# A change to a kernel

A Trainium2 kernel in raw Bass. Each change is traced through the code before it is run; then its result is given, and at the end why.

## The inputs

From the reference program:

~~~python
kernel_name = 'mk_gps_d1_gnn_r8_b8b90d'
~~~

The reference program's inputs, by name, type and shape:

~~~text
x: float32 [6250, 256]
src: int32 [206250]
dst: int32 [206250]
edge_weight: float32 [206250]
L0_gnn_W6: float32 [256, 256]
L0_gnn_b6: float32 [256]
L0_gnn_W7: float32 [256, 256]
L0_gnn_b7: float32 [256]
L0_gnn_Wp: float32 [256, 256]
L0_gnn_bp: float32 [256]
L0_mix_wq: float32 [256, 256]
L0_mix_wk: float32 [256, 256]
L0_mix_wv: float32 [256, 256]
L0_mix_wo: float32 [256, 256]
L0_mix_bo: float32 [256]
L0_mix_ln_k_g: float32 [64]
L0_mix_ln_k_b: float32 [64]
L0_mix_ln_v_g: float32 [64]
L0_mix_ln_v_b: float32 [64]
L0_ffn_Wr: float32 [256, 8]
L0_ffn_br: float32 [8]
L0_ffn_W1: float32 [8, 256, 512]
L0_ffn_b1: float32 [8, 512]
L0_ffn_W2: float32 [8, 512, 256]
L0_ffn_b2: float32 [8, 256]
L0_ffn_gamma: float32 [256]
L0_ffn_beta: float32 [256]
~~~

## The kernel

This version passes the check below. Parts that the changes do not touch are left out, as marked.

~~~python
import concourse.bass as bass
from concourse import mybir
from contextlib import ExitStack
N = 6250
D = 256
E = 206250
NE = 8
F = 512
CAPACITY = 977.0
P = 128
W = 32
QT = 4
R = 125
NT = N // R
HI = -(-N // P)
AW = max(HI * P, N + W)
# ... lines 17 to 23 stand in the diff
PD = 14
RT = 7
HR = NT * RT
ZB = 96
SL = 64
CR = 1000
SP_ = 2 * SL + P
RQ = 6
TW = 258
# ... lines 33 to 35 left out
CHUNKS = [(c, min(4, NT - c)) for c in range(0, NT, 4)]
NC = len(CHUNKS)
# ... lines 38 to 40 left out
DB = 8
NA = 5
GW = 16
RG = -(-T // GW)
RB = 2
# ... lines 46 to 52 stand in the diff
AP_ = NT * P
BATCHES = [(t, min(DB, T - t)) for t in range(0, T, DB)]
BUILD_AT = {}
for _d in range(ND):
    for _t in range(KT):
        BUILD_AT.setdefault(_d * PD + _t * PD // KT, []).append(_d * KT + _t)
MULT_AT = {}
for _d in range(ND):
# ... lines 61 to 98 stand in the diff
        s = max(s, ready_step((i + 1) * R))
        at[s] = i
# ... lines 101 to 113 left out
        at = ready_step((CHUNKS[c][0] + CHUNKS[c][1]) * R)
# ... lines 115 to 117 left out
    at = ready_step((CHUNKS[NC - 2][0] + CHUNKS[NC - 2][1]) * R)
    plan += [(at, [seg]) for seg in a[:4]]
    a = a[4:]
    at = ready_step(N)
# ... lines 122 to 124 left out
    for at, segs in plan:
# ... lines 126 to 129 left out
STREAM_AT = stream_steps()
STEPS1 = max(STREAM_AT) + 1
Y_STEPS = 3 * NT + 1
# ... lines 133 to 140 stand in the diff
fp32 = mybir.dt.float32
i32 = mybir.dt.int32
# ... lines 143 to 151 stand in the diff
def gnn_block(nc, srcT, srcR, dstT, dstR, dstO, wO, wT, x, W6, b6, W7, b7, Wp, bp, wkvT, woT, wq, bo, lng, lnb,
              Wr, br, W1, b1, W2, b2, gamma, beta, need, out):
    ctx = ExitStack()
    with ctx:
        def sb(name, shape, dt=fp32):
            return ctx.enter_context(nc.sbuf_tensor(name, shape, dt))
        def dram(name, shape, dt=fp32):
            return nc.dram_tensor(name, shape, dt, kind="Internal").ap()
        def sem(name):
            return ctx.enter_context(nc.semaphore(name))
        t1 = dram("t1", [N, TW])
# ... lines 163 to 171 left out
        src = sb("src", [P, T], i32)
        srcf = src[:, :].bitcast(fp32)
        rel = sb("rel", [P, T])
        wn = sb("wn", [P, T])
        accb = sb("accb", [P, 3 * (CR + SP_)])
        acc = accb[:, 0:2 * (CR + SP_)].rearrange("p (h n) -> p h n", h=2)
        degr = accb[0:1, 2 * (CR + SP_):3 * (CR + SP_)]
        xb = sb("xb", [P, NT * XC])
        X = xb[:, :].rearrange("p (t c) -> p t c", c=XC)
        ab = sb("ab", [P, 2 * AP_ + 8])
        A = [ab[0:R, k * AP_:(k + 1) * AP_].rearrange("p (h c) -> p h c", c=P) for k in range(2)]
        A1 = [ab[0:R, k * AP_ + 1:(k + 1) * AP_ + 1].rearrange("p (h c) -> p h c", c=P) for k in range(2)]
        ringb = sb("ringb", [P, RQ * QT * TW])
        msg = ringb[:, :].rearrange("p (s c) -> p s c", c=TW)
        Sb = sb("Sb", [P, 3, QT, W])
        Eq = sb("Eq", [P, 2, QT, W])
        wn4 = sb("wn4", [P, 2, QT])
        mbuf = sb("mbuf", [P, 2056])
# ... lines 190 to 196 stand in the diff
        Lb = mlb[:, 2 * MLS * HR:2 * MLS * (HR + R)].rearrange("p (s c) -> p s c", c=R)
        iof = sb("iof", [P, max(HR, P)])
        pidx = sb("pidx", [P, 1])
        ident = sb("ident", [P, P])
        fold = sb("fold", [P, W])
        ones = sb("ones", [P, P])
# ... lines 203 to 218 left out
        xt = kvb[:, 0:2 * D].rearrange("p (k d) -> p k d", d=D)
        xT = kvb[:, 2 * D:2 * D + 4 * R].rearrange("p (k h c) -> p k h c", k=2, h=2)
        kvs = kvb[:, 4 * D:6 * D]
# ... lines 222 to 226 left out
        mv = sb("mv", [P, 2, LNB, 2])
# ... lines 228 to 234 stand in the diff
        rt = sb("rt", [1, 16, NE])
        rti = rt[0:1, 13, 0:2].bitcast(i32)
# ... lines 237 to 250 left out
        dT = ringb[:, 0:T].bitcast(i32)
# ... lines 252 to 259 left out
        hot_hi = hotb[:, :, DB * R:DB * (R + NT)].rearrange("p r (j c) -> p r j c", j=DB)
# ... lines 261 to 275 stand in the diff
        dOx = dOf.bitcast(i32)
        wOx = mbuf[0:RG, 0:GW * P + 2]
# ... lines 278 to 286 left out
        bdt = ab[:, AP_:AP_ + D].rearrange("p (h c) -> p h c", h=2)
# ... lines 288 to 297 left out
        F2 = ring(ab, 2 * 8 * 4 * R, RF)
# ... lines 299 to 306 stand in the diff
            return ap[i * R:(i + 1) * R, 0:D]
# ... lines 308 to 314 stand in the diff
        s_dig, s_pc, s_st = (sem(k) for k in ("s_dig", "s_pc", "s_st"))
        s_hh, s_hl, s_wa, s_wp, s_dm = (sem(k) for k in ("s_hh", "s_hl", "s_wa", "s_wp", "s_dm"))
        s_nv, s_nsq, s_nx = (sem(k) for k in ("s_nv", "s_nsq", "s_nx"))
        s_qb, s_rel = sem("s_qb"), sem("s_rel")
        s_dcp, s_dsum, s_rsd, s_flag = (sem(k) for k in ("s_dcp", "s_dsum", "s_rsd", "s_flag"))
        s_g = [sem(f"s_g{i}") for i in range(RQ)]
        s_eq, s_S, s_mm, s_cp, s_tr, s_add, s_dad, s_pass = (
            sem(k) for k in ("s_eq", "s_S", "s_mm", "s_cp", "s_tr", "s_add", "s_dad", "s_pass"))
        s_xs, s_M, s_L, s_az, s_bld, s_ev, s_r0, s_mul, s_lc, s_tc = (
            sem(k) for k in ("s_xs", "s_M", "s_L", "s_az", "s_bld", "s_ev", "s_r0", "s_mul", "s_lc", "s_tc"))
# ... lines 325 to 329 left out
        l_t2 = [sem("l_t2_0"), sem("l_t2_1")]
        l_xr, l_w2, l_rdi, l_rb = (sem(k) for k in ("l_xr", "l_w2", "l_rdi", "l_rb"))
        l_ap = [sem(f"l_ap{k}") for k in range(5)]
        s_bd, s_mp, s_ma = sem("s_bd"), sem("s_mp"), sem("s_ma")
        l_yx, l_y = [sem("l_yx0"), sem("l_yx1")], [sem("l_y0"), sem("l_y1")]
        s_yad, s_ybo = sem("s_yad"), sem("s_ybo")
# ... lines 336 to 351 left out
        def loads_of(n, parity):
            return (n + 1 - parity) // 2
# ... lines 354 to 371 left out
        def slot_of(t):
            s = next(at for at, b in BUILD_AT.items() if t in b)
            return s % 2 * MLS + BUILD_AT[s].index(t)
        def r0_before(t):
            return t - -(-t // KT)
        def pe_program(e):
# ... lines 378 to 396 left out
            def kv(s):
                n = s - FIRST
                i, ph = divmod(n, 5)
                k = i % 2
# ... lines 401 to 408 stand in the diff
                if ph == 0:
                    e.wait_ge(l_kx[k], 16 * loads_of(i + 1, k))
# ... lines 411 to 424 left out
            def hidden(i, s, slowly):
# ... lines 426 to 430 left out
                if not slowly:
# ... lines 432 to 434 left out
                    e.matmul(PS[4][0:R, P - 2:P - 1], degr[:, c0:c0 + R], ones[0:1, 0:1], start=True, stop=True)
                for h in range(2):
# ... lines 437 to 472 stand in the diff
# ... lines 473 to 496 left out
            def sums(L, s):
# ... lines 498 to 501 left out
                if s in FIN_AT:
                    dense_turn(L, FIN_AT[s])
                for t in b[:1]:
# ... lines 505 to 512 stand in the diff
# ... lines 513 to 626 left out
            with e.If(flag != 0):
# ... lines 628 to 633 stand in the diff
# ... lines 634 to 684 left out
        def dve_program(e):
# ... lines 686 to 704 left out
            def norm_x(n):
                b, ph = divmod(n, 9)
                k = b % 2
                if n < 0 or b >= NB:
                    return
                if ph == 0:
                    e.wait_ge(l_x[k], 16 * loads_of(b + 1, k))
                    for t in range(LNB):
                        e.bn_stats(st[0:R, k, t, :], X[0:R, LNB * b + t, 0:D]).then_inc(s_nv, 1)
                if ph == 1:
                    e.wait_ge(s_nv, 13 * b + 5)
                    for t in range(LNB):
                        e.bn_aggr(mv[0:R, k, t, :], st[0:R, k, t, :]).then_inc(s_nv, 1)
                if ph == 3:
                    e.wait_ge(s_nsq, b + 1)
                    e.reciprocal(rs[0:R, k, :], rs[0:R, k, :]).then_inc(s_nv, 1)
                if ph == 4:
                    e.wait_ge(s_nv, 13 * b + 11)
                    e.tensor_tensor(mv[0:R, k, :, 0], mv[0:R, k, :, 0], rs[0:R, k, :], ALU.mult).then_inc(s_nv, 1)
# ... lines 724 to 736 stand in the diff
            tc = tq[:, 0:ND]
            def tile_bounds(n):
                if n == 0:
                    e.wait_ge(l_dR, 16)
# ... lines 741 to 759 stand in the diff
                    e.wait_ge(s_qb, 7)
                    e.scalar_tensor_tensor(rel[:, TS:T], hi_f[:, TS:T], float(RT), rel[:, TS:T], ALU.mult,
                                           ALU.add).then_inc(s_qb, 1)
                if n == 14:
                    e.wait_ge(s_qb, 8)
                    e.tensor_copy(srcf[:, TS:T], lo_f[:, TS:T]).then_inc(s_rel, 1)
# ... lines 766 to 779 stand in the diff
            def worst(k, ap):
                e.tensor_reduce(sv[0:1, k:k + 1], ap, AX.X, ALU.max).then_inc(s_st, 1)
            def checks(n):
# ... lines 783 to 786 left out
                if n == 21:
                    e.wait_ge(s_qb, 16)
                    worst(0, tq)
# ... lines 790 to 796 stand in the diff
                    worst(1, tq)
# ... lines 798 to 804 stand in the diff
                    worst(2, tq)
                    worst(9, tt2[:, 0:ND])
# ... lines 807 to 813 stand in the diff
                    worst(3, tc)
# ... lines 815 to 833 stand in the diff
# ... lines 834 to 836 left out
                e.tensor_tensor(hot_hi[:, r, 0:n, :], iof[:, 0:NT].unsqueeze(1).to_broadcast([P, n, NT]),
# ... lines 838 to 847 stand in the diff
# ... lines 848 to 921 left out
            def hidden(i, slowly):
# ... lines 923 to 935 left out
                e.memset(acc[:, :, c0:c0 + R], 0.0).then_inc(s_hz, 1)
                e.memset(degr[:, c0:c0 + R], 0.0).then_inc(s_hz, 1)
# ... lines 938 to 952 stand in the diff
                                rel[:, QT * j:QT * j + QT].unsqueeze(2).to_broadcast([P, QT, W]),
                                ALU.is_equal).then_inc(s_eq, 1)
            def weigh_S(L, j):
                qi, slot = L * NQ + j, j % RQ
                if L == 0:
                    e.wait_ge(s_g[slot], 64 * (j // RQ + 1))
                    e.tensor_tensor(wn4[:, j % 2, :], wn[:, QT * j:QT * j + QT], msg[:, slot * QT:slot * QT + QT, D + 1],
                                    ALU.mult).then_inc(s_eq, 1)
                    e.wait_ge(s_eq, 2 * j + 2)
                    by = wn4[:, j % 2, :]
                else:
                    e.wait_ge(s_eq, 2 * NQ + j + 1)
                    by = wn[:, QT * j:QT * j + QT]
                if qi >= 3:
                    e.wait_ge(s_mm, qi - 2)
                e.tensor_tensor(Sb[:, qi % 3, :, :], Eq[:, j % 2, :, :], by.unsqueeze(2).to_broadcast([P, QT, W]),
                                ALU.mult).then_inc(s_S, 1)
            def settled_window():
# ... lines 971 to 992 stand in the diff
                e.tensor_tensor(o, o, PS[3][:, 0:2 * P].rearrange("p (h c) -> p h c", h=2), ALU.add).then_inc(s_add, 1)
# ... lines 994 to 999 left out
            def hots(s):
                b = BUILD_AT.get(s)
                if not b:
                    return
                if builds_before(s - 1):
                    e.wait_ge(s_bld, builds_before(s - 1))
                n, o, c0 = len(b), s % 2 * MLS, TS + b[0]
                e.tensor_tensor(Mb[:, o:o + n, :], iof[:, 0:HR].unsqueeze(1).to_broadcast([P, n, HR]),
                                rel[:, c0:c0 + n].unsqueeze(2).to_broadcast([P, n, HR]), ALU.is_equal).then_inc(s_M, 1)
                for k in range(n):
                    e.tensor_scalar(Lb[:, o + k, :], iof[:, 0:R], srcf[:, c0 + k:c0 + k + 1], wn[:, c0 + k:c0 + k + 1],
                                    ALU.is_equal, ALU.mult).then_inc(s_L, 1)
            def first_column(t):
                d, k = divmod(t, KT)
                if k == 0:
                    if d >= 2:
# ... lines 1016 to 1029 stand in the diff
                e.sem_clear(w_v)
            def slow_tile(L, col, rows):
# ... lines 1032 to 1096 left out
            with e.If(flag != 0):
# ... lines 1098 to 1100 left out
                for s in range(STEPS0):
                    if s - 1 in HID_AT:
                        hidden(HID_AT[s - 1], True)
# ... lines 1104 to 1130 stand in the diff
            e.wait_ge(l_as[1], 16 * loads_of(ND, 1))
            e.memset(bdt[:, :, :], 0.0).then_inc(s_bd, 1)
# ... lines 1133 to 1139 stand in the diff
            e.wait_ge(s_bd, 6)
            def side_y(n):
# ... lines 1142 to 1144 left out
                    return
# ... lines 1146 to 1151 stand in the diff
            def stream(c, seg, slowly):
# ... lines 1153 to 1203 left out
            with e.If(flag != 0):
                slow_sums(1)
                e.tensor_copy(slow[:, 9:10], iof[:, 0:1]).then_inc(s_pass, 1)
                for s in range(STEPS1):
                    side_y(s - FIRST)
# ... lines 1209 to 1224 stand in the diff
                e.tensor_copy(slow[:, 9:10], iof[:, 0:1]).then_inc(s_pass, 1)
            done = [0]
# ... lines 1227 to 1316 left out
        def act_program(e):
            e.wait_ge(l_w, 16)
            e.wait_ge(s_const, 8)
            def norm_x(n):
                b, ph = divmod(n, 9)
                k = b % 2
                if n < 0 or b >= NB:
                    return
                if ph == 1:
                    e.wait_ge(s_nv, 13 * b + 10)
                    e.activation(rs[0:R, k, :], mv[0:R, k, :, 1], ACT.Sqrt, bias=eps5[0:R, :]).then_inc(s_nsq, 1)
                for t in {6: (0, 1), 7: (2, 3), 8: (4,)}.get(ph, ()):
                    if t == 0:
                        e.wait_ge(s_nv, 13 * b + 13)
                    row = X[0:R, LNB * b + t, 0:D]
                    e.activation(row, row, ACT.Identity, bias=mv[0:R, k, t, 0:1], scale=rs[0:R, k, t:t + 1]).then_inc(s_nx, 1)
            for c, (t0, n) in enumerate(BATCHES):
                r = c % RD
                e.wait_ge(s_hh, c + 1)
# ... lines 1336 to 1342 stand in the diff
            e.wait_ge(s_flag, 1)
            flag = e.value_load(flg[0:1, 0:1], min_val=0, max_val=1)
# ... lines 1345 to 1366 left out
            def hidden(i, slowly):
                row = hid[0:R, i % 2, :]
                e.wait_ge(s_hadd, i + 1)
                if slowly:
# ... lines 1371 to 1382 stand in the diff
                if L * ND + d >= 1:
                    e.wait_ge(s_tc, L * ND + d)
                e.activation(agd[:, 0:wd], PS[3][:, 0:wd], ACT.Copy).then_inc(s_lc, 1)
# ... lines 1386 to 1407 stand in the diff
# ... lines 1408 to 1429 left out
            with e.If(flag != 0):
# ... lines 1431 to 1438 left out
                for s in range(STEPS0):
                    if s - 1 in HID_AT:
                        hidden(HID_AT[s - 1], True)
# ... lines 1442 to 1449 stand in the diff
# ... lines 1450 to 1490 left out
            with e.If(flag != 0):
# ... lines 1492 to 1494 left out
                for s in range(STEPS1):
                    side_y(s - FIRST)
                    for c, seg in STREAM_AT.get(s, ()):
# ... lines 1498 to 1505 stand in the diff
                    if s + 1 in FIN_AT:
                        lift_chunk(1, FIN_AT[s + 1])
# ... lines 1508 to 1523 left out
        def pool_program(e):
# ... lines 1525 to 1535 left out
            def neighbours(n):
                m, a_ = divmod(n, 4)
                if n < 0 or m > 3:
                    return
                o, w_ = 512 * a_, 512 + (m in (0, 3) and a_ == 3)
                if n == 0:
                    e.wait_ge(s_dig, 9)
                    e.wait_ge(s_qb, 2)
                if a_ == 0 and m:
                    e.wait_ge(s_pc, n)
                if m == 0:
                    e.tensor_tensor(diff[:, o:o + w_], dOf[:, o + 1:o + w_ + 1], dOf[:, o:o + w_], ALU.subtract).then_inc(s_pc, 1)
                if m == 1:
                    e.tensor_tensor(prod[:, o:o + w_], diff[:, o:o + w_], diff[:, o + 1:o + w_ + 1], ALU.mult).then_inc(s_pc, 1)
                if m == 2:
                    e.tensor_tensor(psq[:, o:o + w_], prod[:, o:o + w_], prod[:, o:o + w_], ALU.mult).then_inc(s_pc, 1)
                if m == 3:
                    e.tensor_tensor(pair[:, o:o + w_], wOx[:, o:o + w_], wOx[:, o + 1:o + w_ + 1], ALU.add).then_inc(s_pc, 1)
            for c, (t0, n) in enumerate(BATCHES):
                if n > NA:
                    e.wait_ge(s_hh, c + 1)
# ... lines 1557 to 1565 stand in the diff
            e.wait_ge(s_dm, len(BATCHES))
# ... lines 1567 to 1589 left out
        def sp_program(e):
            e.dma_start(src[:, :], srcT).then_inc(l_src, 16)
            e.dma_start(wn[:, :], wT).then_inc(l_w, 16)
            for b in range(2):
# ... lines 1594 to 1602 stand in the diff
            e.dma_start(LNG, lng.rearrange("a d -> (a d)").partition_broadcast(P)).then_inc(l_wts, 16)
            e.dma_start(LNB_, lnb.rearrange("a d -> (a d)").partition_broadcast(P)).then_inc(l_wts, 16)
# ... lines 1605 to 1649 left out
            for s in range(STEPS0):
# ... lines 1651 to 1655 left out
                if s - 1 in HID_AT:
                    i = HID_AT[s - 1]
                    e.wait_ge(s_hrl, i + 1)
                    e.dma_start(tile_rows(t2, i), hid[0:R, i % 2, :]).then_inc(l_t2[i % 2], 16)
# ... lines 1660 to 1665 stand in the diff
                e.dma_start(X[0:R, NT // 5 * p:NT // 5 * (p + 1), 0:D],
                            t2[N // 5 * p:N // 5 * (p + 1), :].rearrange("(t p) d -> p t d", p=R)).then_inc(l_xr, 16)
# ... lines 1668 to 1671 left out
# ... lines 1672 to 1688 stand in the diff
# ... lines 1689 to 1830 left out
~~~

## The check

Each version is built for the chip and then run in the instruction-level simulator with its race detector on. The run must end, and the outputs must be finite and agree with the reference within bounds. A version can fail by a data race, a semaphore race, a deadlock, NaN or inf, wrong values, a read of memory that it has not written, or a refusal by the build. The simulator fills memory that was never written with NaN and refuses most reads of bytes that still belong to an earlier tile.

## Change 1, to the kernel above

~~~diff
--- before.py
+++ after.py
@@ -17,7 +17,11 @@
 TR = -(-E // P)
 ND = 18
 KT = 30
-NQ = -(-(TR - KT * ND) // QT)
+GR = 6
+GT = GR * QT
+NG = -(-(TR - KT * ND) // GT)
+NQ = NG * GR
+NR = NG * QT
 T = KT * ND + QT * NQ
 TS = QT * NQ
 TD = KT * ND
@@ -46,7 +50,6 @@
 CW = 4 * D
 RF = 3
 FIRST = 6
-NG = 10
 MLS = 3
 HK = R + 2 * NT
 XC = D + 1
@@ -61,38 +64,44 @@
     for _k in range(NT):
         MULT_AT.setdefault((_d + 1) * PD + _k * PD // NT, []).append((_d, _k))
 FIN_AT = {(d + 2) * PD: d for d in range(ND)}
-JD = [(d + 2) * PD - 3 for d in range(ND)]
-assert JD[-1] <= NQ and max(len(b) for b in BUILD_AT.values()) <= MLS
+JD = [((d + 2) * PD - 3) // GR for d in range(ND)]
+assert JD[-1] <= NG and max(len(b) for b in BUILD_AT.values()) <= MLS
 ORDER = []
-for _j in range(NQ + 1):
+for _j in range(NG + 1):
     ORDER += [("c", d) for d in range(ND) if JD[d] == _j]
-    if _j < NQ:
-        ORDER.append(("q", _j))
+    if _j < NG:
+        ORDER.append(("g", _j))
 FIRST_TILE = {}
 _t = 0
 for _u in ORDER:
     FIRST_TILE[_u] = _t
-    _t += QT if _u[0] == "q" else KT
+    _t += GT if _u[0] == "g" else KT
 assert _t == T
-UNITS = [("q", j) for j in range(NQ)] + [("c", d) for d in range(ND)]
-COLUMNS = [FIRST_TILE[u] + k for u in UNITS for k in range(QT if u[0] == "q" else KT)]
-LO_MIN = {u: int(FIRST_TILE[u] * P * N / E) - SL for u in UNITS}
-LO_MAX = {u: LO_MIN[u] + 2 * SL for u in UNITS}
-ORIGIN = {u: max(LO_MIN[u], 0) // CR * CR for u in UNITS}
-LAST = max(NQ - 1, max(FIN_AT))
+for _g in range(NG):
+    for _j in range(QT):
+        FIRST_TILE["r", QT * _g + _j] = FIRST_TILE["g", _g] + GR * _j
+COLUMNS = [FIRST_TILE["r", QT * g + j] + r for g in range(NG) for r in range(GR) for j in range(QT)]
+COLUMNS += [FIRST_TILE["c", d] + k for d in range(ND) for k in range(KT)]
+PARTS = [("r", j) for j in range(NR)] + [("c", d) for d in range(ND)]
+LO_MIN = {u: int(FIRST_TILE[u] * P * N / E) - SL for u in PARTS}
+LO_MAX = {u: LO_MIN[u] + 2 * SL for u in PARTS}
+ORIGIN = {u: max(LO_MIN[u], 0) // CR * CR for u in PARTS}
+ADD_AT = {(g + 1) * GR + 1: g for g in range(NG)}
+LAST = max(max(ADD_AT), max(FIN_AT))
 ADDED = []
 for _s in range(LAST + 1):
     if _s in FIN_AT:
         ADDED.append((_s, ("c", FIN_AT[_s])))
-    if _s < NQ:
-        ADDED.append((_s, ("q", _s)))
+    if _s in ADD_AT:
+        ADDED += [(_s, ("r", QT * ADD_AT[_s] + j)) for j in range(QT)]
 ADD_NO = {u: k for k, (_, u) in enumerate(ADDED)}
 ADD_STEP = {u: s for s, u in ADDED}
 NU = len(ADDED)
+assert NU == len(PARTS)
 def adds_before(s):
     return sum(1 for at, _ in ADDED if at < s)
 def ready_step(rows):
-    return 1 + max(ADD_STEP[u] for u in UNITS if LO_MIN[u] < rows)
+    return 1 + max(ADD_STEP[u] for u in PARTS if LO_MIN[u] < rows)
 def hidden_steps():
     at, s = {}, 0
     for i in range(NT):
@@ -133,8 +142,8 @@
 assert FIRST + Y_STEPS <= STEPS1
 _freed = {i: s for s, i in HID_AT.items()}
 _freed1 = {c: s for s, segs in STREAM_AT.items() for c, k in segs if k == "relu1"}
-for _u in UNITS:
-    _low = min(LO_MAX[_u] + (W if _u[0] == "q" else P), N) - CR
+for _u in PARTS:
+    _low = min(LO_MAX[_u] + (W if _u[0] == "r" else P), N) - CR
     assert LO_MAX[_u] + P - ORIGIN[_u] <= CR + SP_
     assert all(_freed[i] < ADD_STEP[_u] for i in range(NT) if i * R < _low), _u
     assert all(_freed1[c] < ADD_STEP[_u] for c in range(NC) if CHUNKS[c][0] * R < _low), _u
@@ -143,9 +152,9 @@
 ALU = mybir.AluOpType
 ACT = mybir.ActivationFunctionType
 AX = mybir.AxisListType
-N_NEED = 3 * (NQ + ND) + 16
+N_NEED = 3 * (NR + ND) + 16
 def limits():
-    rows = [[f(u) for u in UNITS] for f in (LO_MIN.get, LO_MAX.get, ORIGIN.get)]
+    rows = [[f(u) for u in PARTS] for f in (LO_MIN.get, LO_MAX.get, ORIGIN.get)]
     return rows[0] + rows[1] + rows[2] + [
         W - 0.5, 0.5, 0.5, 0.5, 0.5, RT - 0.5, 0.5, RT - 0.5, P - RT + 0.5, 0.5 - (ZB - RT), 0.5, -1e-4, 0.0, -1e-20,
         1e15, 0.0]
@@ -190,7 +199,7 @@
         hid = mbuf[:, 0:2 * D].rearrange("p (k d) -> p k d", d=D)
         yo = mbuf[:, 2 * D:4 * D].rearrange("p (k d) -> p k d", d=D)
         msb = mbuf[:, 4 * D:6 * D].rearrange("p (k d) -> p k d", d=D)
-        ag = mbuf[:, 6 * D:6 * D + 2 * XC].rearrange("p (k c) -> p k c", c=XC)
+        ag = mbuf[:, 6 * D:6 * D + XC]
         agd = sb("agd", [P, XC])
         mlb = sb("mlb", [P, 2 * MLS * (HR + R)])
         Mb = mlb[:, 0:2 * MLS * HR].rearrange("p (s c) -> p s c", c=HR)
@@ -228,7 +237,7 @@
         rs = sb("rs", [P, 2, LNB])
         cs = sb("cs", [P, 2, NC])
         csum = rdi_[:, NT + 2:NT + 4]
-        tbq = sb("tbq", [1, NQ], i32)
+        tbq = sb("tbq", [1, NR], i32)
         tbc = sb("tbc", [1, ND], i32)
         tbt = sb("tbt", [1, TD], i32)
         flg = sb("flg", [1, 1], i32)
@@ -261,15 +270,15 @@
         hot_w = hotb[:, :, DB * (R + NT):DB * HK].rearrange("p r (j c) -> p r j c", j=DB)
         mins = ab[:, HOT:HOT + RG * GW]
         maxs = ab[0:1, HOT + RG * GW:HOT + 2 * RG * GW]
-        U = NQ + ND
+        U = NR + ND
         lomin, lomax, org, thr = (need_[:, k:k + n] for k, n in ((0, U), (U, U), (2 * U, U), (3 * U, 16)))
-        qlo = mlb[:, 0:NQ]
-        clo = mlb[:, NQ:NQ + ND]
-        qhi = mlb[0:1, U:U + NQ]
-        tq = mlb[0:1, U + NQ:U + 2 * NQ]
-        tt = mlb[0:1, U + 2 * NQ:U + 2 * NQ + TD]
-        tt2 = mlb[0:1, U + 2 * NQ + TD:U + 2 * NQ + 2 * TD]
-        TQ_ = U + 2 * NQ + 2 * TD
+        qlo = mlb[:, 0:NR]
+        clo = mlb[:, NR:NR + ND]
+        qhi = mlb[0:1, U:U + NR]
+        tq = mlb[0:1, U + NR:U + 2 * NR]
+        tt = mlb[0:1, U + 2 * NR:U + 2 * NR + TD]
+        tt2 = mlb[0:1, U + 2 * NR + TD:U + 2 * NR + 2 * TD]
+        TQ_ = U + 2 * NR + 2 * TD
         assert TQ_ + R <= 2 * MLS * (HR + R)
         dsum = mlb[:, TQ_:TQ_ + R]
         dOf = kvb[0:RG, 0:GW * P + 2]
@@ -299,8 +308,7 @@
         GAM, BET, b2bc = (ringb[:, k * D:(k + 1) * D] for k in range(3))
         b2r = ringb[0:1, 3 * D:5 * D].rearrange("p (k d) -> p k d", k=2)
         PS = [ctx.enter_context(nc.psum_tensor(f"ps{i}", [P, 512], fp32)) for i in range(8)]
-        psb = PS[2][0:R, 0:HR].rearrange("p (h r) -> p h r", r=RT)
-        TURN = 320
+        psb = [PS[k][0:R, 0:HR].rearrange("p (h r) -> p h r", r=RT) for k in (2, 7)]
         def rows_of(ap, c):
             return ap[CHUNKS[c][0] * R:(CHUNKS[c][0] + CHUNKS[c][1]) * R, :].rearrange("(t p) d -> p t d", p=R)
         def tile_rows(ap, i):
@@ -308,7 +316,7 @@
         def blocks(ap):
             return ap[:, 0:D].rearrange("(b t p) d -> b p t d", t=LNB, p=R)
         s_const = sem("s_const")
-        l_src, l_w, l_dR, l_ins, l_wts = (sem("l_" + k) for k in ("src", "w", "dR", "ins", "wts"))
+        l_src, l_w, l_dR, l_ins, l_nb, l_wts = (sem("l_" + k) for k in ("src", "w", "dR", "ins", "nb", "wts"))
         N_WTS = 8
         l_x = [sem("l_x0"), sem("l_x1")]
         l_t1, l_red, l_bnd, l_dego = (sem(k) for k in ("l_t1", "l_red", "l_bnd", "l_dego"))
@@ -401,8 +409,8 @@
                 if ph == 0 and 1 <= i <= NT:
                     e.wait_ge(s_kv, 8 * i)
                     for h in range(2):
-                        ins = e.matmul(PS[6 + h][:, 0:P], kvs[0:R, D + h * P:D + (h + 1) * P],
-                                       kvs[0:R, h * P:(h + 1) * P], start=i == 1, stop=i == NT)
+                        ins = e.matmul(PS[6][:, h * P:(h + 1) * P], kvs[0:R, D + h * P:D + (h + 1) * P],
+                                       kvs[0:R, h * P:(h + 1) * P], start=i == 1 and h == 0, stop=i == NT)
                     ins.then_inc(s_kk, 1)
                 if n < 0 or i >= NT:
                     return
@@ -437,36 +445,37 @@
                     lhs = accs[:, h, i * R:(i + 1) * R] if slowly else acc[:, h, c0:c0 + R]
                     ins = e.matmul(PS[4][0:R, D:2 * D], lhs, w6[:, h, :], start=h == 0, stop=h == 1)
                 ins.then_inc(s_hmm, 1)
-            def turn(L, j):
-                e.wait_ge(s_cp, L * NQ + j + 1)
-                bank = PS[j % 2]
+            def turn(L, g):
+                e.wait_ge(s_cp, L * NG + g + 1)
+                bank = PS[g % 2]
                 if L == 0:
-                    e.matmul(bank[0:1, TURN + 2 * W:TURN + 3 * W], ag[:, j % 2, D:D + 1], fold[:, :], start=True, stop=True)
+                    e.matmul(bank[0:1, 2 * P:3 * P], ag[:, D:D + 1], ident[:, :], start=True, stop=True)
                 for h in range(2):
-                    ins = e.matmul(bank[:, TURN + h * W:TURN + (h + 1) * W], ag[:, j % 2, h * P:(h + 1) * P],
-                                   fold[:, :], start=True, stop=True)
+                    ins = e.transpose(bank[:, h * P:(h + 1) * P], ag[:, h * P:(h + 1) * P], ident[:, :])
                 ins.then_inc(s_tr, 1)
             def mm(L, j):
                 qi, slot, wd = L * NQ + j, j % RQ, (XC if L == 0 else D)
+                g, r = divmod(j, GR)
                 e.wait_ge(s_g[slot], 64 * (L * len(range(slot, NQ, RQ)) + j // RQ + 1))
                 e.wait_ge(s_S, qi + 1)
-                if j >= 2:
-                    e.wait_ge(s_add, L * NU + ADD_NO["q", j - 2] + 1)
+                if r == 0 and g >= 2:
+                    done = ADD_NO["r", QT * (g - 2) + QT - 1] + 1
+                    e.wait_ge(s_add, L * NU + done)
                     if L == 0:
-                        e.wait_ge(s_dad, ADD_NO["q", j - 2] + 1)
+                        e.wait_ge(s_dad, done)
                 for k in range(QT):
-                    ins = e.matmul(PS[j % 2][k * W:(k + 1) * W, 0:wd], Sb[:, qi % 3, k, :], msg[:, slot * QT + k, 0:wd],
-                                   start=True, stop=True)
+                    ins = e.matmul(PS[g % 2][k * W:(k + 1) * W, 0:wd], Sb[:, qi % 3, k, :], msg[:, slot * QT + k, 0:wd],
+                                   start=r == 0, stop=r == GR - 1)
                 ins.then_inc(s_mm, 1)
             def build(t):
                 s = next(at for at, b in BUILD_AT.items() if t in b)
                 e.wait_ge(s_M, batches_before(s) + 1)
                 e.wait_ge(s_L, t + 1)
-                if t >= 1:
-                    e.wait_ge(s_ev, t)
-                    if r0_before(t):
-                        e.wait_ge(s_r0, r0_before(t))
-                e.matmul(PS[2][0:R, 0:HR], Lb[:, slot_of(t), :], Mb[:, slot_of(t), :],
+                if t >= 2:
+                    e.wait_ge(s_ev, t - 1)
+                    if r0_before(t - 1):
+                        e.wait_ge(s_r0, r0_before(t - 1))
+                e.matmul(PS[(2, 7)[t % 2]][0:R, 0:HR], Lb[:, slot_of(t), :], Mb[:, slot_of(t), :],
                          start=True, stop=True).then_inc(s_bld, 1)
             def dense(L, d, k):
                 wd = XC if L == 0 else D
@@ -505,8 +514,8 @@
                     build(t)
                 for d, k in m[:2]:
                     dense(L, d, k)
-                if s < NQ:
-                    turn(L, s)
+                if s in ADD_AT:
+                    turn(L, ADD_AT[s])
                 for t in b[1:2]:
                     build(t)
                 for d, k in m[2:]:
@@ -628,6 +637,8 @@
                 slow_sums(1)
                 e.wait_ge(s_pass, 2)
                 e.sem_inc(s_mul, 5 * ND)
+                for k in range(5):
+                    e.wait_ge(l_ap[k], 16 * ND)
                 for s in range(STEPS1):
                     side_y(s - FIRST)
                     for c, seg in STREAM_AT.get(s, ()):
@@ -724,13 +735,14 @@
                 if ph == 5:
                     e.wait_ge(s_nv, 13 * b + 12)
                     e.tensor_scalar(mv[0:R, k, :, 0], mv[0:R, k, :, 0], -1.0, None, ALU.mult).then_inc(s_nv, 1)
-            by4 = mins[:, 0:TS].rearrange("p (q j) -> p q j", j=QT)
+            by_run = mins[:, 0:TS].rearrange("p (g r j) -> p g j r", r=GR, j=QT)
             mind = mins[:, TS:T]
             by30 = mind.rearrange("p (d k) -> p d k", k=KT)
             maxd = maxs[:, TS:T]
             max30 = maxd.rearrange("p (d k) -> p d k", k=KT)
-            rel4 = rel[:, 0:TS].rearrange("p (q j) -> p q j", j=QT)
-            dT4 = dT[:, 0:TS].rearrange("p (q j) -> p q j", j=QT)
+            rel4 = rel[:, 0:TS].rearrange("p (g r j) -> p g r j", r=GR, j=QT)
+            dT4 = dT[:, 0:TS].rearrange("p (g r j) -> p g r j", r=GR, j=QT)
+            qlo3 = qlo.rearrange("p (g j) -> p g j", j=QT)
             tt30 = tt.rearrange("p (d k) -> p d k", k=KT)
             tt29 = tt2[:, 0:ND * (KT - 1)]
             tt29v = tt29.rearrange("p (d k) -> p d k", k=KT - 1)
@@ -741,19 +753,20 @@
                     e.tensor_reduce(red[:, 0, :], dR3, AX.X, ALU.min).then_inc(s_qb, 1)
                 if n == 1:
                     e.tensor_reduce(red[:, 1, :], dR3, AX.X, ALU.max).then_inc(s_qb, 1)
-                if n == 2:
-                    e.wait_ge(l_ins, 16 * 4)
+                if n == 24:
+                    e.wait_ge(l_nb, 16 * 2)
                     e.tensor_copy(dOf, dOx).then_inc(s_dig, 1)
                 if n == 9:
                     e.wait_ge(l_bnd, 32)
-                    e.tensor_reduce(qlo, by4, AX.X, ALU.min).then_inc(s_qb, 1)
+                    e.tensor_reduce(qlo3, by_run, AX.X, ALU.min).then_inc(s_qb, 1)
                 if n == 10:
-                    e.tensor_reduce(qhi, maxs[:, 0:TS].rearrange("p (q j) -> p q j", j=QT), AX.X, ALU.max).then_inc(s_qb, 1)
+                    e.tensor_reduce(qhi.rearrange("p (g j) -> p g j", j=QT),
+                                    maxs[:, 0:TS].rearrange("p (g r j) -> p g j r", r=GR, j=QT), AX.X, ALU.max).then_inc(s_qb, 1)
                     e.tensor_reduce(clo, by30, AX.X, ALU.min).then_inc(s_qb, 1)
                 if n == 11:
                     e.wait_ge(s_qb, 5)
-                    e.wait_ge(l_ins, 16 * 4)
-                    e.tensor_tensor(rel4, dT4, qlo.unsqueeze(2).to_broadcast([P, NQ, QT]), ALU.subtract).then_inc(s_qb, 1)
+                    e.wait_ge(l_ins, 16 * 2)
+                    e.tensor_tensor(rel4, dT4, qlo3.unsqueeze(2).to_broadcast([P, NG, GR, QT]), ALU.subtract).then_inc(s_qb, 1)
                 if n == 12:
                     e.tensor_tensor(rel[:, TS:T], dT[:, TS:T], mind, ALU.subtract).then_inc(s_qb, 1)
                 if n == 13:
@@ -766,14 +779,14 @@
                 if n == 15:
                     e.tensor_tensor(tt30, by30[0:1, :, :], clo[0:1, :].unsqueeze(2).to_broadcast([1, ND, KT]),
                                     ALU.subtract).then_inc(s_qb, 1)
-                    e.tensor_tensor(tq, qlo[0:1, :], org[:, 0:NQ], ALU.subtract).then_inc(s_qb, 1)
+                    e.tensor_tensor(tq, qlo[0:1, :], org[:, 0:NR], ALU.subtract).then_inc(s_qb, 1)
                 if n == 16:
                     e.wait_ge(s_qb, 10)
                     e.tensor_copy(tbt[:, :], tt).then_inc(s_qb, 1)
                     e.tensor_copy(tbq[:, :], tq).then_inc(s_qb, 1)
                 if n == 17:
                     e.wait_ge(s_qb, 12)
-                    e.tensor_tensor(tc, clo[0:1, :], org[:, NQ:U], ALU.subtract).then_inc(s_qb, 1)
+                    e.tensor_tensor(tc, clo[0:1, :], org[:, NR:U], ALU.subtract).then_inc(s_qb, 1)
                 if n == 18:
                     e.wait_ge(s_qb, 13)
                     e.tensor_copy(tbc[:, :], tc).then_inc(s_qb, 1)
@@ -790,7 +803,7 @@
                     worst(6, tt29)
                 if n == 22:
                     e.wait_ge(s_st, 4)
-                    e.tensor_tensor(tq, lomin[:, 0:NQ], qlo[0:1, :], ALU.subtract).then_inc(s_qb, 1)
+                    e.tensor_tensor(tq, lomin[:, 0:NR], qlo[0:1, :], ALU.subtract).then_inc(s_qb, 1)
                     e.tensor_tensor(tt29v, by30[0:1, :, 1:KT], by30[0:1, :, 0:KT - 1], ALU.subtract).then_inc(s_qb, 1)
                 if n == 23:
                     e.wait_ge(s_qb, 18)
@@ -798,7 +811,7 @@
                     worst(7, tt29)
                 if n == 24:
                     e.wait_ge(s_st, 6)
-                    e.tensor_tensor(tq, qlo[0:1, :], lomax[:, 0:NQ], ALU.subtract).then_inc(s_qb, 1)
+                    e.tensor_tensor(tq, qlo[0:1, :], lomax[:, 0:NR], ALU.subtract).then_inc(s_qb, 1)
                     e.tensor_scalar(tt2[:, 0:ND], tt30[:, :, KT - 1], -1.0, None, ALU.mult).then_inc(s_qb, 1)
                 if n == 25:
                     e.wait_ge(s_qb, 20)
@@ -807,7 +820,7 @@
                     worst(8, tt30[:, :, KT - 1])
                 if n == 26:
                     e.wait_ge(s_st, 9)
-                    e.tensor_tensor(tc, lomin[:, NQ:U], clo[0:1, :], ALU.subtract).then_inc(s_qb, 1)
+                    e.tensor_tensor(tc, lomin[:, NR:U], clo[0:1, :], ALU.subtract).then_inc(s_qb, 1)
                     e.tensor_tensor(tt, maxd, mind[0:1, :], ALU.subtract).then_inc(s_qb, 1)
                 if n == 27:
                     e.wait_ge(s_qb, 22)
@@ -815,19 +828,19 @@
                     worst(5, tt)
                 if n == 28:
                     e.wait_ge(s_st, 11)
-                    e.tensor_tensor(tc, clo[0:1, :], lomax[:, NQ:U], ALU.subtract).then_inc(s_qb, 1)
+                    e.tensor_tensor(tc, clo[0:1, :], lomax[:, NR:U], ALU.subtract).then_inc(s_qb, 1)
                 if n == 29:
                     e.wait_ge(s_qb, 23)
                     worst(4, tc)
-                if n == 110:
+                if n == 126:
                     e.wait_ge(s_pc, 12)
                     e.tensor_reduce(fl[0:RG, 0:1], psq, AX.X, ALU.max).then_inc(s_st, 1)
-                if n == 116:
+                if n == 132:
                     e.wait_ge(s_pc, 16)
                     e.tensor_reduce(fl[0:RG, 1:2], pair, AX.X, ALU.min).then_inc(s_st, 1)
-                if n == 122:
+                if n == 133:
                     e.tensor_reduce(fl[0:RG, 2:3], wOx, AX.X, ALU.min).then_inc(s_st, 1)
-                if n == 123:
+                if n == 134:
                     e.wait_ge(s_st, 15)
                     e.tensor_scalar(fl[0:RG, 1:3], fl[0:RG, 1:3], -1.0, None, ALU.mult).then_inc(s_st, 1)
             for c, (t0, n) in enumerate(BATCHES):
@@ -838,10 +851,10 @@
                                 hi_f[:, t0:t0 + n].unsqueeze(2).to_broadcast([P, n, NT]), ALU.is_equal).then_inc(s_hh, 1)
                 e.tensor_tensor(hot_lo[:, r, 0:n, :], iof[:, 0:R].unsqueeze(1).to_broadcast([P, n, R]),
                                 lo_f[:, t0:t0 + n].unsqueeze(2).to_broadcast([P, n, R]), ALU.is_equal).then_inc(s_hl, 1)
-                norm_x(c - 2)
-                tile_bounds(c - 8)
-                checks(c - 8)
-            for n in range(len(BATCHES) - 8, 124):
+                norm_x(c - 10)
+                tile_bounds(c - 14)
+                checks(c - 14)
+            for n in range(len(BATCHES) - 14, 135):
                 tile_bounds(n)
                 checks(n)
             e.wait_ge(s_dm, len(BATCHES))
@@ -938,15 +951,14 @@
                 freed[0] += 2
             regs = {}
             def columns_of(kind, table, n, group, width):
-                g, k = divmod(n, group)
-                if k == 0:
+                if n % group == 0:
                     m = min(group, table.shape[1] - n)
                     for j in range(m):
-                        if (kind, g % 2, j) not in regs:
-                            regs[kind, g % 2, j] = e.alloc_register(f"{kind}{g % 2}_{j}")
-                    e.reg_load([regs[kind, g % 2, j] for j in range(m)], table[0:1, n:n + m])
+                        if (kind, j) not in regs:
+                            regs[kind, j] = e.alloc_register(f"{kind}_{j}")
+                    e.reg_load([regs[kind, j] for j in range(m)], table[0:1, n:n + m])
                     for j in range(m):
-                        regs[kind, g * group + j, "at"] = e.snap(regs[kind, g % 2, j], min_val=0, max_val=width)
+                        regs[kind, n + j, "at"] = e.snap(regs[kind, j], min_val=0, max_val=width)
                 return regs[kind, n, "at"]
             def equal(L, j):
                 e.tensor_tensor(Eq[:, j % 2, :, :], iof[:, 0:W].unsqueeze(1).to_broadcast([P, QT, W]),
@@ -971,22 +983,23 @@
                 if added[0]:
                     e.wait_ge(s_add, added[0])
                 e.wait_ge(s_hz, freed[0])
-            def add(L, j):
-                b = columns_of(f"q{L}_", tbq, j, 8, CR + SP_ - W)
-                settled_window()
-                e.wait_ge(s_tr, L * NQ + j + 1)
-                o = acc[:, :, bass.ds(b, W)]
-                bank = PS[j % 2]
-                e.tensor_tensor(o, o, bank[:, TURN:TURN + 2 * W].rearrange("p (h c) -> p h c", h=2),
-                                ALU.add).then_inc(s_add, 1)
-                if L == 0:
-                    if added[0]:
-                        e.wait_ge(s_dad, added[0])
-                    o = degr[:, bass.ds(b, W)]
-                    e.tensor_tensor(o, o, bank[0:1, TURN + 2 * W:TURN + 3 * W], ALU.add).then_inc(s_dad, 1)
-                added[0] += 1
+            def add(L, g):
+                bank = PS[g % 2]
+                for j in range(QT):
+                    b = columns_of(f"q{L}", tbq, QT * g + j, 16, CR + SP_ - W)
+                    settled_window()
+                    e.wait_ge(s_tr, L * NG + g + 1)
+                    o = acc[:, :, bass.ds(b, W)]
+                    e.tensor_tensor(o, o, bank[:, 0:2 * P].rearrange("p (h c) -> p h c", h=2)[:, :, j * W:(j + 1) * W],
+                                    ALU.add).then_inc(s_add, 1)
+                    if L == 0:
+                        if added[0]:
+                            e.wait_ge(s_dad, added[0])
+                        o = degr[:, bass.ds(b, W)]
+                        e.tensor_tensor(o, o, bank[0:1, 2 * P + j * W:2 * P + (j + 1) * W], ALU.add).then_inc(s_dad, 1)
+                    added[0] += 1
             def add_chunk(L, d):
-                b = columns_of(f"c{L}_", tbc, d, 2, CR + SP_ - P)
+                b = columns_of(f"c{L}", tbc, d, 6, CR + SP_ - P)
                 settled_window()
                 e.wait_ge(s_tc, L * ND + d + 1)
                 o = acc[:, :, bass.ds(b, P)]
@@ -1016,14 +1029,14 @@
                         e.wait_ge(s_mul, 5 * (d - 1))
                         e.wait_ge(l_as[d % 2], 16 * loads_of(d - 1, d % 2))
                     e.memset(A[d % 2][:, :, ZB:P], 0.0).then_inc(s_az, 1)
-                    columns_of("t", tbt, t, 10, P - RT)
+                    columns_of("t", tbt, t, KT, P - RT)
                     return
-                b = columns_of("t", tbt, t, 10, P - RT)
+                b = columns_of("t", tbt, t, KT, P - RT)
                 e.wait_ge(s_ev, t + 1)
                 if r0_before(t):
                     e.wait_ge(s_r0, r0_before(t))
                 o = A[d % 2][:, :, bass.ds(b, 1)]
-                e.tensor_tensor(o, o, psb[:, :, 0:1], ALU.add).then_inc(s_r0, 1)
+                e.tensor_tensor(o, o, psb[t % 2][:, :, 0:1], ALU.add).then_inc(s_r0, 1)
             def settle(ins):
                 ins.then_inc(w_v, 1)
                 e.wait_ge(w_v, 1)
@@ -1104,27 +1117,30 @@
                     kv(s)
             with e.Else():
                 hots(0)
-                equal(0, 0)
-                weigh_S(0, 0)
+                for j in range(2):
+                    equal(0, j)
+                    weigh_S(0, j)
                 for s in range(STEPS0):
                     b = BUILD_AT.get(s, [])
+                    if s + 2 < NQ:
+                        equal(0, s + 2)
+                        weigh_S(0, s + 2)
                     if s in HID_AT and HID_AT[s] and HID_AT[s] % 8 == 0:
                         merge()
-                    hots(s + 1)
                     if s in FIN_AT:
                         add_chunk(0, FIN_AT[s])
                     for t in b[:1]:
                         first_column(t)
-                    if s < NQ:
-                        add(0, s)
-                    for t in b[1:]:
+                    if s in ADD_AT:
+                        add(0, ADD_AT[s])
+                    for t in b[1:2]:
                         first_column(t)
+                    hots(s + 1)
                     if s - 1 in HID_AT:
                         hidden(HID_AT[s - 1], False)
+                    for t in b[2:]:
+                        first_column(t)
                     kv(s)
-                    if s + 1 < NQ:
-                        equal(0, s + 1)
-                        weigh_S(0, s + 1)
                 e.tensor_copy(slow[:, 8:9], iof[:, 0:1]).then_inc(s_pass, 1)
             e.wait_ge(s_kk, NT)
             e.wait_ge(s_mul, 5 * ND)
@@ -1133,7 +1149,7 @@
             e.wait_ge(s_bd, 1)
             for h in range(2):
                 for o in (0, 64):
-                    e.tensor_scalar(bdt[o:o + 64, h, o:o + 64], PS[6 + h][o:o + 64, o:o + 64], 1.0 / N, None,
+                    e.tensor_scalar(bdt[o:o + 64, h, o:o + 64], PS[6][o:o + 64, h * P + o:h * P + o + 64], 1.0 / N, None,
                                     ALU.mult).then_inc(s_bd, 1)
             e.wait_ge(l_w2, 16 * 6)
             e.tensor_tensor(BOP, bo_b, bp_b, ALU.add).then_inc(s_bd, 1)
@@ -1146,6 +1162,8 @@
                 e.wait_ge(s_kmm, NT + i + 1)
                 if i >= 2:
                     e.wait_ge(l_y[k], 16 * loads_of(i - 1, k))
+                else:
+                    e.wait_ge(l_t2[k], 16 * loads_of(NT, k))
                 e.tensor_tensor(hid[0:R, k, :], PS[5][0:R, 0:D], yo[0:R, k, :], ALU.add).then_inc(s_yad, 1)
                 e.wait_ge(s_yad, i + 1)
                 e.tensor_tensor(hid[0:R, k, :], hid[0:R, k, :], BOP[0:R, :], ALU.add).then_inc(s_ybo, 1)
@@ -1209,16 +1227,17 @@
                     for c, seg in STREAM_AT.get(s, ()):
                         stream(c, seg, True)
             with e.Else():
-                equal(1, 0)
-                weigh_S(1, 0)
+                for j in range(2):
+                    equal(1, j)
+                    weigh_S(1, j)
                 for s in range(STEPS1):
+                    if s + 2 < NQ:
+                        equal(1, s + 2)
+                        weigh_S(1, s + 2)
                     if s in FIN_AT:
                         add_chunk(1, FIN_AT[s])
-                    if s < NQ:
-                        add(1, s)
-                    if s + 1 < NQ:
-                        equal(1, s + 1)
-                        weigh_S(1, s + 1)
+                    if s in ADD_AT:
+                        add(1, ADD_AT[s])
                     side_y(s - FIRST)
                     for c, seg in STREAM_AT.get(s, ()):
                         stream(c, seg, False)
@@ -1336,7 +1355,7 @@
                 for j in range(min(NA, n)):
                     e.activation(hot_w[:, r, j, :], hot_hi[:, r, j, :], ACT.Copy,
                                  scale=wn[:, t0 + j:t0 + j + 1]).then_inc(s_wa, 1)
-                norm_x(c - 2)
+                norm_x(c - 10)
             e.wait_ge(s_rsd, 1)
             e.activation(scl[0:R, :, 1], scl[0:R, :, 0], ACT.Sqrt).then_inc(s_nsq, 1)
             e.wait_ge(l_wts, 16 * N_WTS)
@@ -1371,12 +1390,12 @@
                     e.activation(row, row, ACT.Relu).then_inc(s_hrl, 1)
                 else:
                     e.activation(row, row, ACT.Relu, scale=scl[0:R, i, 1:2]).then_inc(s_hrl, 1)
-            def lift(L, j):
-                qi, wd = L * NQ + j, (XC if L == 0 else D)
-                e.wait_ge(s_mm, qi + 1)
-                if qi >= 2:
-                    e.wait_ge(s_tr, qi - 1)
-                e.activation(ag[:, j % 2, 0:wd], PS[j % 2][:, 0:wd], ACT.Copy).then_inc(s_cp, 1)
+            def lift(L, g):
+                wd = XC if L == 0 else D
+                e.wait_ge(s_mm, L * NQ + GR * (g + 1))
+                if L * NG + g >= 1:
+                    e.wait_ge(s_tr, L * NG + g)
+                e.activation(ag[:, 0:wd], PS[g % 2][:, 0:wd], ACT.Copy).then_inc(s_cp, 1)
             def lift_chunk(L, d):
                 wd = XC if L == 0 else D
                 e.wait_ge(s_mul, 5 * (L * ND + d + 1))
@@ -1386,22 +1405,20 @@
             regs = {}
             def evict(t):
                 d, k = divmod(t, KT)
-                g, m = divmod(t, 10)
-                if m == 0:
-                    w_ = min(10, TD - t)
-                    for j in range(w_):
-                        if (g % 2, j) not in regs:
-                            regs[g % 2, j] = e.alloc_register(f"a{g % 2}_{j}")
-                    e.reg_load([regs[g % 2, j] for j in range(w_)], tbt[0:1, t:t + w_])
-                    for j in range(w_):
-                        regs["at", t + j] = e.snap(regs[g % 2, j], min_val=0, max_val=P - RT)
+                if k == 0:
+                    for j in range(KT):
+                        if j not in regs:
+                            regs[j] = e.alloc_register(f"a_{j}")
+                    e.reg_load([regs[j] for j in range(KT)], tbt[0:1, t:t + KT])
+                    for j in range(KT):
+                        regs["at", t + j] = e.snap(regs[j], min_val=0, max_val=P - RT)
                 b = regs["at", t]
                 e.wait_ge(s_bld, t + 1)
                 if k == 0:
                     e.wait_ge(s_az, d + 1)
-                    e.activation(A[d % 2][:, :, bass.ds(b, RT)], psb, ACT.Copy).then_inc(s_ev, 1)
+                    e.activation(A[d % 2][:, :, bass.ds(b, RT)], psb[t % 2], ACT.Copy).then_inc(s_ev, 1)
                 else:
-                    e.activation(A1[d % 2][:, :, bass.ds(b, RT - 1)], psb[:, :, 1:RT], ACT.Copy).then_inc(s_ev, 1)
+                    e.activation(A1[d % 2][:, :, bass.ds(b, RT - 1)], psb[t % 2][:, :, 1:RT], ACT.Copy).then_inc(s_ev, 1)
             def scale_rows(s):
                 for t in range(4 * s, min(4 * s + 4, NT)):
                     if t == 0:
@@ -1442,8 +1459,8 @@
                     kv(s)
             with e.Else():
                 for s in range(STEPS0):
-                    if s < NQ:
-                        lift(0, s)
+                    if s + 1 in ADD_AT:
+                        lift(0, ADD_AT[s + 1])
                     for t in BUILD_AT.get(s, ()):
                         evict(t)
                     scale_rows(s)
@@ -1498,8 +1515,8 @@
                         stream(c, seg)
             with e.Else():
                 for s in range(STEPS1):
-                    if s < NQ:
-                        lift(1, s)
+                    if s + 1 in ADD_AT:
+                        lift(1, ADD_AT[s + 1])
                     side_y(s - FIRST)
                     for c, seg in STREAM_AT.get(s, ()):
                         stream(c, seg)
@@ -1557,9 +1574,9 @@
                     e.tensor_tensor(hot_w[:, c % RD, NA:n, :], hot_hi[:, c % RD, NA:n, :],
                                     wn[:, t0 + NA:t0 + n].unsqueeze(2).to_broadcast([P, n - NA, NT]),
                                     ALU.mult).then_inc(s_wp, 1)
-                if c % 6 == 0:
-                    neighbours(c // 6 - 2)
-            for n in range(max((len(BATCHES) - 1) // 6 - 1, 0), 16):
+                if c % 5 == 0:
+                    neighbours(c // 5 - 8)
+            for n in range(max((len(BATCHES) - 1) // 5 - 7, 0), 16):
                 neighbours(n)
             e.wait_ge(l_t1, 16 * NB)
             e.wait_ge(s_rel, 1)
@@ -1594,9 +1611,9 @@
                 e.dma_start(X[0:R, LNB * b:LNB * b + LNB, 0:D], blocks(x)[b]).then_inc(l_x[b], 16)
             e.dma_start(dR3, dstR.rearrange("g (q e) -> g q e", e=P)).then_inc(l_dR, 16)
             e.dma_start(dT, dstT).then_inc(l_ins, 16)
-            e.dma_start(dOx, dstO).then_inc(l_ins, 16)
-            e.dma_start(wOx, wO).then_inc(l_ins, 16)
             e.dma_start(need_, need).then_inc(l_ins, 16)
+            e.dma_start(dOx, dstO).then_inc(l_nb, 16)
+            e.dma_start(wOx, wO).then_inc(l_nb, 16)
             for to, fr in ((w6, W6), (wkv, wkvT), (wr, Wr)):
                 e.dma_start(to[:, :, :], fr.rearrange("(h p) n -> p h n", p=P)).then_inc(l_wts, 16)
             e.dma_start(B6[:, :], b6.rearrange("a d -> (a d)").partition_broadcast(P)).then_inc(l_wts, 16)
@@ -1660,6 +1677,12 @@
                 if s == LATE_AT:
                     load_late_weights()
             e.dma_start(rsd_in.rearrange("(t p) -> p t", p=R), rdi[0:R, :], allow_slow_non_contiguous=True).then_inc(l_rdi, 16)
+            def y_load(i):
+                k = i % 2
+                e.dma_start(xt[0:R, k, :], tile_rows(t1, i)).then_inc(l_yx[k], 16)
+                e.dma_start(yo[0:R, k, :], tile_rows(x, i)).then_inc(l_yx[k], 16)
+            y_load(0)
+            y_load(1)
             for k in range(2):
                 e.wait_ge(l_t2[k], 16 * loads_of(NT, k))
             for p in range(5):
@@ -1672,17 +1695,12 @@
             root_load(0)
             def side_y(n):
                 i, ph = divmod(n, 3)
-                if n < 0 or ph:
-                    return
-                if 1 <= i <= NT:
+                if ph == 0 and 1 <= i <= NT:
                     e.wait_ge(s_ybo, i)
                     e.dma_start(tile_rows(y0, i - 1), hid[0:R, (i - 1) % 2, :]).then_inc(l_y[(i - 1) % 2], 16)
-                if i < NT:
-                    k = i % 2
-                    if i >= 2:
-                        e.wait_ge(s_yad, i - 1)
-                    e.dma_start(xt[0:R, k, :], tile_rows(t1, i)).then_inc(l_yx[k], 16)
-                    e.dma_start(yo[0:R, k, :], tile_rows(x, i)).then_inc(l_yx[k], 16)
+                if ph == 1 and 1 <= i < NT - 1:
+                    e.wait_ge(s_yad, i)
+                    y_load(i + 1)
             def stream(c, seg):
                 (i0, n), k = CHUNKS[c], c % 2
                 j, ci = half(c)
~~~

### Trace

1. Hunks in order.
- Constants: GR=6, GT=24, NG=ceil(1072/24)=45, NQ=270, NR=180, T=1620, TS=1080. The old `NG = 10` goes.
- Plan: runs "r" replace quads "q"; ADD_AT, LAST, PARTS, N_NEED.
- Buffers: `ag` loses its second copy, `tbq` is [1,NR], mlb views shift, `psb` becomes banks 2 and 7, `TURN` goes, l_nb is new.
- PE: kv sums both halves in PS[6]; `turn`, `mm`, `build` change; slow-branch waits on l_ap.
- DVE: by_run, rel4, qlo3, moved check times, `columns_of`, `add`, `first_column`, main loop order, PS[6] read, l_t2 wait.
- ACT: norm_x lag, `lift`, `evict`. Pool: neighbours timing. SP: l_nb loads, early y_load, side_y.

2. Do column order and views agree? COLUMNS runs g, then r, then j, so column 24g+4r+j holds tile FIRST_TILE["r",4g+j]+r. `"p (g r j) -> p g j r"` reduces over r and leaves one minimum per (g,j), index 4g+j. rel4 keeps p,g,r,j and `qlo3.unsqueeze(2)` repeats over r. mm step j=6g+r takes columns 4j..4j+3 = 24g+4r+k. Consistent. A run is 768 edges at about 33 per node, so about 24 rows inside W=32.

3. Tail: T=1620 against 1612 real tiles. The last run starts at tile 1614: int(1614*128*6250/206250)=6260, LO_MIN 6196, LO_MAX 6324, ORIGIN 6000. Padding at destination 6249 would fit; the host fill is left out. RG goes from 101 to 102, below 128. TQ_=198+360+1080=1638, plus 125, below 2850.

4. Accumulation. `start=r == 0` on `PS[g % 2][k * W:(k + 1) * W, 0:wd]`: does one start clear another lane's sum? The Trainium skill's PSUM page gives a zero region of bank × written quadrants; the four outputs sit in four separate quadrants, so no. Trips: g=0 uses j=0..5, PS[0]; g=1 j=6..11, PS[1]; g=2 starts at j=12 in PS[0].

5. Can `turn` destroy sums in the bank? It writes columns 0:384, over the sums at 0:257. lift(g) waits `s_mm >= L*NQ+GR*(g+1)` (6 for g=0), copies to ag, raises s_cp; turn waits `s_cp >= L*NG+g+1`. The sums are already in ag. The next writer, j=12, waits s_add and s_dad at ADD_NO["r",3]+1, so the DVE has read everything. lift(1) waits s_tr>=1 before overwriting ag. The degree matmul writes [1,128] with ident, and the transposes overwrite their own columns only. fp32 in and out is legal. Closed for g=44 as well: lift waits 270.

6. `add`: slice j*W of each half, then degr from columns 256+32j. Each trip waits settled_window and `s_dad >= added[0]`; overlapping windows are ordered. One PSUM input per instruction, as required.

7. kv in PS[6]: `start=i == 1 and h == 0`. h=0 clears the bank's bits; h=1 with start False finds clear bits and overwrites columns 128:256; afterwards the bits of both halves are set. The DVE waits `s_kk, NT` and reads `h * P + o`.

8. build over two banks. build(t) waits `s_ev >= t-1` and r0_before(t-1), so evictions and first columns through t-2, the same bank's previous user. New overlap: evict(t+1) may run while first_column(t) updates A. first_column(t) touches column b_t; evict(t+1) writes b_{t+1}+1 onwards, and b_{t+1}>=b_t for sorted tiles that the checks guard. Disjoint. evict(t+2) follows build(t+2), which waits r0 through t. The DVE reads bank t%2 only after s_ev>=t+1, so ACT and DVE do not share that bank then.

9. Deadlock in the new look-ahead? DVE step s issues weigh_S(s+2), waiting `s_mm >= s`, i.e. mm(s-1). PE reaches mm(s-1) after its step s-2, whose builds use hots(s-2) from DVE step s-3 and first columns from DVE step s-2 at latest. mm(s) needs S(s), made in DVE step s-2. The gather for s+2 reuses the slot of s-4. hots(s+1) now follows add(s); its builds come in PE step s+1, and it waits only builds before step s. turn at 6g+7 needs lift at ACT step 6g+6, which needs mm(6g+5). A third build of step s needs first_column of b[0], issued before add. No cycle.

10. Eq is refilled two quads later by the same DVE queue, after weigh_S(j-1) waited on s_eq for an increment of a DVE instruction issued after weigh_S(j-2)'s read, so that read is complete; and the write of weigh to Sb slot qi%3 waits s_mm>=qi-2. s_eq>=2j+2 is met only by equal(j) and the wn4 write of j. Layer 1 prologue waits s_mm>=268 and 269, both past.

11. Check timing. BATCHES is 203. The copy into dOf is at n=24, c=38; Pool's neighbours(0) comes at c=40 and waits s_dig 9. Pool n=15 is at c=115; DVE waits s_pc 12 at c=140, s_pc 16 at c=146, s_st 15 at c=148. The trailing DVE range(189,135) and Pool range(33,16) are empty, and nothing is skipped. l_ins now has two loads and waits 32; l_nb two loads and 32. Other waits on l_ins would lie in lines left out.

12. SP early loads: y_load(0) and (1) write xt and yo before the l_t2 wait. Is the kv stage still reading xt? kv ends near step 6+250; the last hidden tile is ready only past step 271, and SP has waited `s_hrl` for it, a chain through PE's later matmul, DVE and ACT. The Trainium skill states matmuls complete in program order, so PE reads are over. hid, previously protected by the SP order, now has `e.wait_ge(l_t2[k], 16 * loads_of(NT, k))`: 25 stores each, 400. Loads i+1=2..49 wait s_yad>=i, the reader of slot i-1. The last store is at i=50.

13. Registers. DVE kinds q0, q1, c0, c1, t now take 16+16+6+6+30=74, against 60 before; one reg_load names 30 registers. Single buffering is safe in order: loads fall at n%group==0 after the previous group's last use, and k==0 coincides with t%30==0. The Trainium skill does not say how many registers an engine has or a load may name, so no failure follows, but the build could object. The old NG or UNITS in left-out lines cannot be checked either.

14. Weighing: no printed line leads to a fault. The riskiest new access is evict(t+1) against first_column(t) in A, closed by the sorted columns and `r0_before(t - 1)`; the riskiest build item is the register count. The forecast is that it passes.

Verdict before the run: it passes the check (chance of passing: 70 in 100).

### Result

The version failed with a data race.

~~~text
RaceCondition: Single-core race (core 0)
WRITE(ab) without proper synchronization with prior op WRITE(ab) which is Activation instruction #1076, but this WRITE is only synchronized with Activation instructions through #1075.
Prior Instruction I-41045 : ACT Activation out=[dt.float32@ab_set:R[Activation_tmp_41043][[12808, 125], [128, 50], [1, 7]]] in=[dt.float32@ps2_set:[[512, 125], [1, 350]], 0, 1, 0] func=ActivationFunctionType.Copy  update:S[s_ev]++1
Current Instruction I-41053 : ACT Activation out=[dt.float32@ab_set:R[Activation_tmp_41051][[12808, 125], [128, 50], [1, 6]]] in=[dt.float32@ps7_set+1:[[512, 125], [7, 50], [1, 6]], 0, 1, 0] func=ActivationFunctionType.Copy  update:S[s_ev]++1
~~~

## Why change 1 failed

Another version passed the same check. Against the failing version:

~~~diff
--- before.py
+++ after.py
@@ -408,9 +408,11 @@
                 k = i % 2
                 if ph == 0 and 1 <= i <= NT:
                     e.wait_ge(s_kv, 8 * i)
+                    if i == 1:
+                        e.matmul(PS[6][:, 0:2 * P], ones[0:1, :], degr[:, CR:CR + 2 * P], start=True, stop=False)
                     for h in range(2):
                         ins = e.matmul(PS[6][:, h * P:(h + 1) * P], kvs[0:R, D + h * P:D + (h + 1) * P],
-                                       kvs[0:R, h * P:(h + 1) * P], start=i == 1 and h == 0, stop=i == NT)
+                                       kvs[0:R, h * P:(h + 1) * P], start=False, stop=i == NT and h == 1)
                     ins.then_inc(s_kk, 1)
                 if n < 0 or i >= NT:
                     return
@@ -1414,6 +1416,8 @@
                         regs["at", t + j] = e.snap(regs[j], min_val=0, max_val=P - RT)
                 b = regs["at", t]
                 e.wait_ge(s_bld, t + 1)
+                if t >= 1:
+                    e.wait_ge(s_ev, t)
                 if k == 0:
                     e.wait_ge(s_az, d + 1)
                     e.activation(A[d % 2][:, :, bass.ds(b, RT)], psb[t % 2], ACT.Copy).then_inc(s_ev, 1)
~~~

The reported pair is two consecutive evictions into the same A buffer. `[1, 7]` from ps2 is the `k == 0` branch writing columns b to b+6. `[1, 6]` from ps7 offset by 1 is the next tile, writing b'+1 to b'+6.

A tile of 128 edges at about 33 per node moves the window about four columns, so the two writes likely overlap near b+5 and b+6. Their order matters: the later tile must overwrite the earlier one's tail.

Before the change, `e.wait_ge(s_ev, t)` in `build(t)`, followed by `e.wait_ge(s_bld, t + 1)` in `evict(t)`, carried the completion of eviction t-1 back to ACT through PE. With two banks, build(t) waits only `e.wait_ge(s_ev, t - 1)`, and only for `t >= 2`. Build 1 therefore needs no eviction, and by these waits alone each eviction is ordered one too few. The pair is likely tiles 0 and 1; the message shows k=0 and a later odd tile, and the waits leave only the next tile, k=1, unordered. It says synchronisation reaches #1075, while the prior write is #1076.

The repair's `if t >= 1: e.wait_ge(s_ev, t)` in `evict` restores the order itself, so it is a cure. The repair's other hunk, which opens PS[6] with one `start=True` matmul over both halves, does not touch `ab`, and no run shown says whether it was needed. That these two same-engine overlapping writes need proper synchronization comes from the message. The Trainium skill calls ScalarE's queue strict FIFO; harm on a chip is unclear (not run).

The trace in hindsight. Step 8 failed. It correctly derived that build(t) waits for "evictions and first columns through t-2", then tested only evict(t+1) and evict(t+2) against first_column(t), and PSUM bank reuse. It never compared evict(t+1) with evict(t), although both write `A[d % 2]` or its shifted view `A1[d % 2]` in the same tile buffer. Step 14 repeated the narrow pairing by naming evict(t+1) against first_column as the riskiest access.

Two printed facts showed the fault. The windows are `bass.ds(b, RT)` and `bass.ds(b, RT - 1)`, with RT = 7, while the tiles advance by about four rows. The removed waits `if t >= 1: e.wait_ge(s_ev, t)` also ordered ACT with itself through `s_bld`, and nothing printed in the new `evict` replaced that. The disjointness found between b_t and columns from b_{t+1}+1 onwards holds, but covers only the DVE's single column. The recounted totals in steps 3, 5, 11 and 13 stand.

To carry over. When a PSUM result is double-buffered and a producer's wait is relaxed by one, check the evictions against each other: if their destination windows overlap, the old wait may have been their only ordering, even on one engine.
